# Deepening the phase A software pipeline: normalisation, rope, row scatter, query transpose and value copy moved to later slots

A Trainium2 kernel in raw Bass, reviewed for correctness before it was run.

## The reference

~~~python
import numpy as np
import jax
import jax.numpy as jnp
def _softmax(x, axis=-1):
    return jax.nn.softmax(x, axis=axis)
def _gelu(x):
    return jax.nn.gelu(x, approximate=True)
def _silu(x):
    return jax.nn.silu(x)
def _sigmoid(x):
    return jax.nn.sigmoid(x)
def _layernorm(x, axis=-1, eps=1e-05):
    m = jnp.mean(x, axis=axis, keepdims=True)
    v = jnp.var(x, axis=axis, keepdims=True)
    return (x - m) / jnp.sqrt(v + eps)
def _scatter_add(tgt, idx, src, axis=0):
    return tgt.at[idx].add(src)
def _segment_sum(src, seg, n):
    return jax.ops.segment_sum(src, seg, n)
kernel_name = 'mk_cond_resid_d4_seqx_r8_82753c'
def setup_inputs(seed: int=0):
    np.random.seed(seed)
    _w = jnp.asarray
    def _rec_inputs():
        import jax
        import jax.numpy as jnp
        _rk = jax.random.key(seed)
        x = -7.109e-05 + 0.9999 * jax.random.normal(jax.random.fold_in(_rk, 1), (128, 32, 256), jnp.float32)
        _lenS = 32 - jax.random.randint(jax.random.fold_in(_rk, 7), (128,), 0, max(1, 32 // 4) + 1, jnp.int32)
        _lenS2 = 32 - jax.random.randint(jax.random.fold_in(_rk, 8), (128,), 0, max(1, 32 // 4) + 1, jnp.int32)
        itok_B_1_198 = jax.random.randint(jax.random.fold_in(_rk, 11), (128,), 1, 199, jnp.int32)
        itok_Bx257_0_4111 = jax.random.randint(jax.random.fold_in(_rk, 12), (128, 257), 0, 514, jnp.int32)
        itok_B_37_3939 = jax.random.randint(jax.random.fold_in(_rk, 13), (128,), 37, 3940, jnp.int32)
        itok_B_0_7 = jax.random.randint(jax.random.fold_in(_rk, 14), (128,), 0, 8, jnp.int32)
        fside_8xS_0 = -0.00162727 + 0.0609077 * jax.random.normal(jax.random.fold_in(_rk, 15), (8, 32), jnp.float32)
        return (x, itok_B_1_198, itok_Bx257_0_4111, itok_B_37_3939, itok_B_0_7, fside_8xS_0)
    x, itok_B_1_198, itok_Bx257_0_4111, itok_B_37_3939, itok_B_0_7, fside_8xS_0 = _rec_inputs()
    def _L0_cond_setup():
        import jax, jax.numpy as jnp
        import numpy as np
        B, C, T = (128, 32, 256)
        S, D = (200, 32)
        key = jax.random.key(seed)
        k1, k2, k3 = jax.random.split(key, 3)
        x = jax.random.normal(k1, (B, C, T), dtype=jnp.float32)
        conditions = jax.random.randint(k2, (B,), 0, S, dtype=jnp.int64)
        weights = jax.random.normal(k3, (S, C, D), dtype=jnp.float32) / jnp.sqrt(jnp.float32(C))
        return {'x': x, 'conditions': conditions, 'weights': weights}
    _L0_cond_all = _L0_cond_setup()
    _L0_cond_in = {k: v for k, v in _L0_cond_all.items() if k in ('weights',)}
    del _L0_cond_all
    def _L1_cond_setup():
        import jax, jax.numpy as jnp
        import numpy as np
        H, G, HD = (8, 4, 32)
        GSZ = H // G
        BLOCK = 16
        WINDOW = 128
        SCALE = 256.0 ** (-0.5)
        EPS = 1e-06
        THETA = 10000.0
        B, T, D = (16, 4, 256)
        NBLK = 257
        def _rms(x, scale):
            var = jnp.mean(x * x, axis=-1, keepdims=True)
            return x * jax.lax.rsqrt(var + EPS) * (1.0 + scale)
        def _rope(x, pos):
            half = HD // 2
            inv = 1.0 / THETA ** (jnp.arange(half, dtype=jnp.float32) / half)
            ang = pos[:, :, None].astype(jnp.float32) * inv
            cos = jnp.cos(ang)[:, None, :, :]
            sin = jnp.sin(ang)[:, None, :, :]
            x1, x2 = (x[..., :half], x[..., half:])
            return jnp.concatenate([x1 * cos - x2 * sin, x2 * cos + x1 * sin], axis=-1)
        key = jax.random.key(seed)
        ks = jax.random.split(key, 10)
        inv_d = 1.0 / np.sqrt(D)
        return {'x': jax.random.normal(ks[0], (B, T, D), jnp.float32), 'Wq': jax.random.normal(ks[1], (H * HD, D), jnp.float32) * inv_d, 'Wk': jax.random.normal(ks[2], (G * HD, D), jnp.float32) * inv_d, 'Wv': jax.random.normal(ks[3], (G * HD, D), jnp.float32) * inv_d, 'Wo': jax.random.normal(ks[4], (D, H * HD), jnp.float32) * inv_d, 'q_norm_scale': jax.random.normal(ks[5], (HD,), jnp.float32) * 0.02, 'k_norm_scale': jax.random.normal(ks[6], (HD,), jnp.float32) * 0.02, 'k_blocks': jax.random.normal(ks[7], (B * NBLK, G, BLOCK, HD), jnp.float32), 'v_blocks': jax.random.normal(ks[8], (B * NBLK, G, BLOCK, HD), jnp.float32), 'block_tables': jnp.arange(B * NBLK, dtype=jnp.int32).reshape(B, NBLK), 'kv_lens': jax.random.randint(ks[9], (B,), 0, 512, dtype=jnp.int32)}
    _L1_cond_all = _L1_cond_setup()
    _L1_cond_in = {k: v for k, v in _L1_cond_all.items() if k in ('Wq', 'Wk', 'Wv', 'Wo', 'q_norm_scale', 'k_norm_scale', 'k_blocks', 'v_blocks')}
    del _L1_cond_all
    def _L2_cond_setup():
        import jax, jax.numpy as jnp
        import numpy as np
        B, C, D, T, N_SUBJECTS = (128, 32, 32, 256, 8)
        key = jax.random.key(seed)
        kx, ks, kw = jax.random.split(key, 3)
        x = jax.random.normal(kx, (B, C, T), dtype=jnp.float32)
        subjects = jax.random.randint(ks, (B,), 0, N_SUBJECTS, dtype=jnp.int64)
        weights = jax.random.normal(kw, (N_SUBJECTS, C, D), dtype=jnp.float32) * (1.0 / C ** 0.5)
        return {'x': x, 'subjects': subjects, 'weights': weights}
    _L2_cond_all = _L2_cond_setup()
    _L2_cond_in = {k: v for k, v in _L2_cond_all.items() if k in ('weights',)}
    del _L2_cond_all
    def _L3_cond_setup():
        import jax, jax.numpy as jnp
        import numpy as np
        B, C, T = (64, 32, 256)
        D, N = (32, 8)
        key = jax.random.key(seed)
        k_x, k_s, k_w, k_b = jax.random.split(key, 4)
        scale = 1.0 / np.sqrt(C)
        x = jax.random.normal(k_x, (B, C, T), dtype=jnp.float32)
        subjects = jax.random.randint(k_s, (B,), 0, N, dtype=jnp.int64)
        weights = jax.random.normal(k_w, (N, C, D), dtype=jnp.float32) * scale
        bias = jax.random.normal(k_b, (N, D), dtype=jnp.float32) * scale
        return {'x': x, 'subjects': subjects, 'weights': weights, 'bias': bias}
    _L3_cond_all = _L3_cond_setup()
    _L3_cond_in = {k: v for k, v in _L3_cond_all.items() if k in ('weights',)}
    del _L3_cond_all
    return {'x': x, 'itok_B_1_198': itok_B_1_198, 'itok_Bx257_0_4111': itok_Bx257_0_4111, 'itok_B_37_3939': itok_B_37_3939, 'itok_B_0_7': itok_B_0_7, 'fside_8xS_0': fside_8xS_0, 'L0_cond_weights': _L0_cond_in['weights'], 'L1_cond_Wq': _L1_cond_in['Wq'], 'L1_cond_Wk': _L1_cond_in['Wk'], 'L1_cond_Wv': _L1_cond_in['Wv'], 'L1_cond_Wo': _L1_cond_in['Wo'], 'L1_cond_q_norm_scale': _L1_cond_in['q_norm_scale'], 'L1_cond_k_norm_scale': _L1_cond_in['k_norm_scale'], 'L1_cond_k_blocks': _L1_cond_in['k_blocks'], 'L1_cond_v_blocks': _L1_cond_in['v_blocks'], 'L2_cond_weights': _L2_cond_in['weights'], 'L3_cond_weights': _L3_cond_in['weights']}
def reference(x, itok_B_1_198, itok_Bx257_0_4111, itok_B_37_3939, itok_B_0_7, fside_8xS_0, L0_cond_weights, L1_cond_Wq, L1_cond_Wk, L1_cond_Wv, L1_cond_Wo, L1_cond_q_norm_scale, L1_cond_k_norm_scale, L1_cond_k_blocks, L1_cond_v_blocks, L2_cond_weights, L3_cond_weights):
    import jax
    import jax.numpy as jnp
    def _L0_cond_ref(x, conditions, weights):
        import jax, jax.numpy as jnp
        import numpy as np
        B, C, T = (128, 32, 256)
        S, D = (200, 32)
        w = weights[conditions]
        return jnp.einsum('bct,bcd->bdt', x, w)
    def _L1_cond_ref(x, Wq, Wk, Wv, Wo, q_norm_scale, k_norm_scale, k_blocks, v_blocks, block_tables, kv_lens):
        import jax, jax.numpy as jnp
        import numpy as np
        H, G, HD = (8, 4, 32)
        GSZ = H // G
        BLOCK = 16
        WINDOW = 128
        SCALE = 256.0 ** (-0.5)
        EPS = 1e-06
        THETA = 10000.0
        B, T, D = (16, 4, 256)
        NBLK = 257
        def _rms(x, scale):
            var = jnp.mean(x * x, axis=-1, keepdims=True)
            return x * jax.lax.rsqrt(var + EPS) * (1.0 + scale)
        def _rope(x, pos):
            half = HD // 2
            inv = 1.0 / THETA ** (jnp.arange(half, dtype=jnp.float32) / half)
            ang = pos[:, :, None].astype(jnp.float32) * inv
            cos = jnp.cos(ang)[:, None, :, :]
            sin = jnp.sin(ang)[:, None, :, :]
            x1, x2 = (x[..., :half], x[..., half:])
            return jnp.concatenate([x1 * cos - x2 * sin, x2 * cos + x1 * sin], axis=-1)
        Bx, Tx, _ = x.shape
        q = jnp.einsum('btd,od->bto', x, Wq).reshape(Bx, Tx, H, HD).transpose(0, 2, 1, 3)
        k = jnp.einsum('btd,od->bto', x, Wk).reshape(Bx, Tx, G, HD).transpose(0, 2, 1, 3)
        v = jnp.einsum('btd,od->bto', x, Wv).reshape(Bx, Tx, G, HD).transpose(0, 2, 1, 3)
        q = _rms(q, q_norm_scale)
        k = _rms(k, k_norm_scale)
        pos = kv_lens[:, None] + jnp.arange(Tx, dtype=jnp.int32)
        q = _rope(q, pos)
        k = _rope(k, pos)
        slot = pos // BLOCK
        off = pos % BLOCK
        blk = jnp.take_along_axis(block_tables, slot, axis=1)
        k_blocks = k_blocks.at[blk, :, off, :].set(k.transpose(0, 2, 1, 3))
        v_blocks = v_blocks.at[blk, :, off, :].set(v.transpose(0, 2, 1, 3))
        k_all = k_blocks[block_tables].transpose(0, 2, 1, 3, 4).reshape(Bx, G, -1, HD)
        v_all = v_blocks[block_tables].transpose(0, 2, 1, 3, 4).reshape(Bx, G, -1, HD)
        S = k_all.shape[2]
        qg = q.reshape(Bx, G, GSZ, Tx, HD)
        scores = jnp.einsum('bghtd,bgsd->bghts', qg, k_all) * SCALE
        kpos = jnp.arange(S, dtype=jnp.int32)
        allowed = (kpos[None, None, :] <= pos[:, :, None]) & (kpos[None, None, :] > pos[:, :, None] - WINDOW)
        scores = jnp.where(allowed[:, None, None, :, :], scores, -jnp.inf)
        p = jax.nn.softmax(scores, axis=-1)
        o = jnp.einsum('bghts,bgsd->bghtd', p, v_all).reshape(Bx, H, Tx, HD)
        o = o.transpose(0, 2, 1, 3).reshape(Bx, Tx, H * HD)
        return jnp.einsum('bto,do->btd', o, Wo)
    def _L2_cond_ref(x, subjects, weights):
        import jax, jax.numpy as jnp
        import numpy as np
        B, C, D, T, N_SUBJECTS = (128, 32, 32, 256, 8)
        w = weights[subjects]
        out = jnp.einsum('bct,bcd->bdt', x, w)
        return out
    def _L3_cond_ref(x, subjects, weights, bias):
        import jax, jax.numpy as jnp
        import numpy as np
        B, C, T = (64, 32, 256)
        D, N = (32, 8)
        w = weights[subjects]
        b = bias[subjects]
        out = jnp.einsum('bct,bcd->bdt', x, w)
        out = out + b[:, :, None]
        return out
    x = x + _L0_cond_ref(x, itok_B_1_198, L0_cond_weights)
    x = x + _L1_cond_ref(x, L1_cond_Wq, L1_cond_Wk, L1_cond_Wv, L1_cond_Wo, L1_cond_q_norm_scale, L1_cond_k_norm_scale, L1_cond_k_blocks, L1_cond_v_blocks, itok_Bx257_0_4111, itok_B_37_3939)
    x = x + _L2_cond_ref(x, itok_B_0_7, L2_cond_weights)
    x = x + _L3_cond_ref(x, itok_B_0_7, L3_cond_weights, fside_8xS_0)
    return x
_drawn_inputs = setup_inputs
def setup_inputs(seed=0):
    import zlib
    import numpy as np
    out = dict(_drawn_inputs(seed))
    spreads = {}
    factors = {'fside_8xS_0': 3.405,
     'L1_cond_q_norm_scale': 8.0,
     'L1_cond_k_norm_scale': 64.0,
     'L1_cond_k_blocks': 3.406,
     'L1_cond_Wk': 2.989}
    for name, (base, spread) in spreads.items():
        noise = np.random.default_rng([zlib.crc32(name.encode()), seed]).standard_normal(out[name].shape)
        drawn = base * np.exp(spread * noise) if base else spread * noise
        out[name] = jnp.asarray(drawn.astype(out[name].dtype))
    for name, factor in factors.items():
        out[name] = (out[name] * factor).astype(out[name].dtype)
    return out
~~~

## The kernel before

This version passed the check below.

Parts that the change does not touch are left out, as marked.

~~~python
import math
from contextlib import ExitStack
import numpy as np
import concourse.bass as bass
from concourse import mybir
F32 = mybir.dt.float32
I32 = mybir.dt.int32
BF16 = mybir.dt.bfloat16
ALU = mybir.AluOpType
ACT = mybir.ActivationFunctionType
AX = mybir.AxisListType
P = 128
B, T, D = 128, 32, 256
H, G, HD = 8, 4, 32
GSZ = H // G
BLOCK, WINDOW = 16, 128
SUBJ = 8
EPS = 1e-6
TB = P // T
NT = B // TB
SPAN = WINDOW // BLOCK
NI = 3
SLOTS = SPAN + NI
JH = (SLOTS + 1) // 2
WS = 2 * JH
GB = 8
NG = B // GB
WP = GB * WS
WPX = (2 * GB - 1) * JH + 8
KEYS = WS * BLOCK
BE = G * BLOCK * HD
FAR = 1.0e6
MASKED = 2.0 ** 100
HEADS = H + G
QK = HEADS * HD
QKV = QK + G * HD
C_ID, C_BM, C_KAP, C_INV, C_IOTA, C_ITEM = 0, 128, 132, 132 + KEYS, 148 + KEYS, 148 + KEYS + 388
C_END = C_ITEM + NI
# ... lines 39 to 59 left out
def build(nc, x, conditions, tables, kv_lens, subjects, bias, w0, w2, w2t, w3, wqkv, wo, q_scale, k_scale,
          k_cache, v_cache, consts, out):
    NBLK = tables.shape[1]
    NCACHE = k_cache.shape[0]
    ctx = ExitStack()
    with ctx:
        def sb(name, shape, dt=F32):
            return ctx.enter_context(nc.sbuf_tensor(name, shape, dt))
        def sem(name):
            return ctx.enter_context(nc.semaphore(name))
        d_w = [nc.dram_tensor(f"d_w{k}", (B, T * T), F32).ap() for k in range(2)]
        d_w23 = nc.dram_tensor("d_w23", (SUBJ, T * T), F32).ap()
        d_item = nc.dram_tensor("d_item", (B, NI), F32).ap()
        d_m1 = nc.dram_tensor("d_m1", (P, P), F32).ap()
        d_m2 = nc.dram_tensor("d_m2", (P, P), F32).ap()
        d_win = nc.dram_tensor("d_win", (2, B, WS), F32).ap()
        new_rows = nc.dram_tensor("new_rows", (B * NI * BLOCK, 2 * G * HD), F32).ap()
        patched = [nc.dram_tensor(f"patched_{k}", (B * NI, BE), F32).ap() for k in "kv"]
# ... lines 78 to 81 left out
        wsubj = sb("wsubj", [T, 4, SUBJ, T])
        wqkv_sb = sb("wqkv_sb", [P, 2, QKV])
        wo_sb = sb("wo_sb", [P, GSZ, D])
        cst = sb("cst", [P, C_END])
        gain = sb("gain", [P, HEADS, HD])
        scales = sb("scales", [P, 2, HD])
        cos = sb("cos", [P, NT, HD // 2])
# ... lines 89 to 107 left out
        WORK = 10240
# ... lines 109 to 146 left out
        x1t = [cut(D).rearrange("p (c t) -> p c t", c=2) for _ in range(2)]
        sq = [cut(QK) for _ in range(2)]
        qn = [cut(QK) for _ in range(2)]
        qg = [cut(QK) for _ in range(2)]
        ra = [cut(QK) for _ in range(2)]
        rb = [cut(QK) for _ in range(2)]
        qkvr = [cut(QKV) for _ in range(4)]
        st = [cut(3 * HEADS) for _ in range(2)]
        at[0] = 0
        qs = [cut(GB * GSZ * T) for _ in range(2)]
# ... lines 157 to 186 left out
        ps = [ctx.enter_context(nc.psum_tensor(f"ps{k}", [P, 512], F32)) for k in range(8)]
# ... lines 188 to 206 left out
        s_wbd, s_l0, s_x1, s_xc, s_xt, s_xtc, s_qkv = (sem(n) for n in ("mix0_ready", "mix0_done", "x1_ready", "x1_kept", "x1_transposed", "x1t_ready", "qkv_done"))
        s_sq, s_v, s_ss, s_st, s_rc, s_qn, s_qg, s_ra, s_rb, s_qr, s_qt, s_qtc = (sem(n) for n in (
            "squares", "v_copied", "square_sums", "norms", "norm_recips", "normed", "gained", "rope_cos", "rope_sin",
            "qk_ready", "q_transposed", "qt_ready"))
        s_scat = [sem(f"rows_scattered{k}") for k in range(4)]
        s_stage = [sem(f"new_rows_loaded{k}") for k in range(2)]
        s_addk, s_addv, s_patched = sem("k_patched"), sem("v_patched"), sem("patched_stored")
# ... lines 214 to 225 left out
        s_pz, s_ri, s_bi = sem("probs_cleared"), sem("row_indices"), sem("window_indices")
        psl, psx, psq, psqt = ps[0:2], ps[2:4], ps[4:6], ps[6:8]
        pss, pspt, pskv = ps[0:4], ps[4], ps[5]
        pso, psot = ps[6], ps[7][:, 0:256]
# ... lines 230 to 236 left out
        A_UN = 4
        NU = NG * GB
# ... lines 239 to 256 left out
        def window_columns(bank):
            a = bank[:, 0:4 * WPX].rearrange("p (o m) -> p o m", o=4)
            lap = a[:, :, 0:8].unsqueeze(1).broadcast_to([P, 2 * GB, 4, 8])
            return bass.AP(tensor=lap.tensor, offset=lap.offset, ap=[lap.ap[0], [JH, 2 * GB], lap.ap[2], lap.ap[3]])
        @block.sync
        def _(sp):
            sp.dma_start(kv_i, kv_lens.unsqueeze(1)).then_inc(s_kv, 16)
            sp.dma_start(con_i, conditions.unsqueeze(1)).then_inc(s_cs, 16)
            sp.dma_start(sub_i, subjects.unsqueeze(1)).then_inc(s_cs, 16)
            sp.dma_start(tab_i, tables).then_inc(s_tab, 16)
            sp.wait_ge(s_early, 1)
# ... lines 268 to 299 left out
            for k in range(4):
                sp.wait_ge(s_scat[k], 16 * (NT // 4))
            for w in range(2 * NI):
                s, h = w // 2, w % 2
# ... lines 304 to 318 left out
                if c % 4 == 1:
                    n, b = 4 * i + (c - 9) // 4, ((c - 9) // 4) % 2
                    if valid(n, NT):
                        wait_first(sp, s_x4, n + 1, s_passed[1])
                        sp.dma_start(outv[n], x4[b]).then_inc(s_out[b], 16)
            run_b(sp, b_slot)
            for k in range(2):
                sp.wait_ge(s_out[k], 16 * (NT // 2))
        @block.gpsimd
        def _(pool):
            pool.wait_ge(s_cs, 32)
            pool.indirect_dma_start(out=biasg, out_offset=None, in_=bias,
                                    in_offset=bass.IndirectOffsetOnAxis(ap=sub_i, axis=0),
                                    bounds_check=SUBJ - 1, oob_is_err=False).then_inc(s_biasg, 16)
            pool.indirect_dma_start(out=xmix[:, :], out_offset=None, in_=w0.rearrange("n c d -> n (c d)"),
                                    in_offset=bass.IndirectOffsetOnAxis(ap=con_i, axis=0),
                                    bounds_check=w0.shape[0] - 1, oob_is_err=False).then_inc(s_mixg[0], 16)
            pool.memset(m2, 0.0).then_inc(s_mz, 1)
            pool.memset(zero_row, 0.0).then_inc(s_zero, 1)
            pool.memset(ones, 1.0).then_inc(s_ones, 1)
            def expand(dst, src, sm):
                nc.gpsimd.tensor_tensor(dst.rearrange("p (b d) -> p b d", b=TB),
                                        src.unsqueeze(1).broadcast_to([P, TB, T]),
                                        bmask.unsqueeze(2).broadcast_to([P, TB, T]), ALU.mult).then_inc(sm, 1)
            def a_slot(i, c):
                k = A_UN * i + c - 4
                if valid(k, NT):
                    b = (c - 4) % 2
                    pool.wait_ge(s_qn, k + 1)
                    wait(pool, s_rb, k - 1)
                    wait(pool, s_ra, k - 1)
                    nc.gpsimd.tensor_tensor(qg[b], qn[b], gain[:, :, :].rearrange("p h d -> p (h d)"), ALU.mult).then_inc(s_qg, 1)
                k = A_UN * i + c + 1
                if valid(k, NT):
                    wait(pool, s_l0, k - 1)
                    expand(wbd[(c + 1) % 2], wc[0][:, k, :], s_wbd)
                k = A_UN * i + c - 5
                if valid(k, NT):
                    r = (c - 5) % 4
                    pool.wait_ge(s_qr, k + 1)
                    pool.wait_ge(s_v, k + 1)
                    if isinstance(k, int) and k == 0:
                        pool.wait_ge(s_w23d, 16)
                        pool.wait_ge(s_mixd[0], 16)
                        pool.indirect_dma_start(out=xmix[:, :], out_offset=None, in_=d_w23,
                                                in_offset=bass.IndirectOffsetOnAxis(ap=sub_i, axis=0),
                                                bounds_check=SUBJ - 1, oob_is_err=False).then_inc(s_mixg[1], 16)
                        pool.wait_ge(s_zeroed, 48)
                        pool.wait_ge(s_tidx, 1)
                    wait(pool, s_scat[r], 16 * (i + (c - 9) // 4 + 1))
                    nc.gpsimd.tensor_copy(rowi[:, r:r + 1], toki[:, bass.ds(k, 1)]).then_inc(s_ri, 1)
                    wait_first(pool, s_ri, k + 1, s_passed[0])
                    pool.indirect_dma_start(out=new_rows,
                                            out_offset=bass.IndirectOffsetOnAxis(ap=rowi[:, r:r + 1], axis=0),
                                            in_=qkvr[r][:, H * HD:QKV], in_offset=None,
                                            bounds_check=B * NI * BLOCK - 1, oob_is_err=False).then_inc(s_scat[r], 16)
                    if isinstance(k, int) and 1 <= k <= 2 * NI:
                        e, f = (k - 1) // 2, (k - 1) % 2
                        pool.wait_ge(s_blki, 1)
                        pool.indirect_dma_start(out=arena[:, e, f], out_offset=None, in_=cachev[f],
                                                in_offset=bass.IndirectOffsetOnAxis(ap=blk_i[:, e:e + 1], axis=0),
                                                bounds_check=NCACHE - 1, oob_is_err=False).then_inc(s_itemg, 16)
            pool.wait_ge(s_mix[0], 16)
            pool.wait_ge(s_gain, 1)
            expand(wbd[0], wc[0][:, 0, :], s_wbd)
            for n in range(3 * A_UN):
                a_slot(n // A_UN, n % A_UN)
            with pool.Fori(3, NT // A_UN - 1) as i:
                for c in range(A_UN):
                    a_slot(i, c)
            for n in range(NT - A_UN, NT + 6):
                a_slot(n // A_UN, n % A_UN)
            for w in range(2 * NI):
                s, h = w // 2, w % 2
                pool.wait_ge(s_stage[w % 2], 16 * (w // 2 + 1))
                pool.wait_ge(s_masked, 4 * NI)
                o = arena[:, s, 1].rearrange("p (g o d) -> p g o d", g=G, o=BLOCK)[:, :, 8 * h:8 * h + 8, :]
                nc.gpsimd.tensor_tensor(o, o, stage[:, w % 2, :, G * HD:2 * G * HD]
                                        .rearrange("p o (g d) -> p g o d", g=G), ALU.add).then_inc(s_addv, 1)
            def b_slot(i, c):
                if c % GB == 0:
                    g, par = 2 * i + c // GB + 2, (c // GB) % 2
                    if valid(g, NG):
                        if isinstance(g, int) and g < 2:
                            pool.wait_ge(s_patched, 32 * NI)
                        wait(pool, s_kvt, GB * (g - 1))
# ... lines 405 to 437 left out
        def _(dve):
# ... lines 439 to 456 left out
            v.tensor_scalar(ft, iota(T), f_f, None, ALU.add)
            v.tensor_scalar(low_f, s_f, float(-BLOCK), float(WINDOW - 1), ALU.mult, ALU.add)
            link(v.tensor_scalar(sidx, iota(SLOTS), s_f, float(-SPAN), ALU.add, ALU.add))
            for h in range(GSZ):
# ... lines 461 to 466 left out
            for j in range(SLOTS):
                lag(v.scalar_tensor_tensor((pick, chosen[:, 0:NBLK])[j % 2], iota(NBLK), sidx[:, j:j + 1], tab_f,
                                           ALU.is_equal, ALU.mult, accum_out=blk[:, j:j + 1]))
            dve.wait_ge(s_dve, steps[0])
            link(v.tensor_copy(blk_i, blk[:, SPAN:SLOTS]))
# ... lines 472 to 475 left out
            link(v.tensor_scalar(tmp48, iota(NI * BLOCK), f_f, None, ALU.is_ge))
            v.scalar_tensor_tensor(cov, iota(NI * BLOCK), f32_f, tmp48, ALU.is_lt, ALU.mult)
            v.tensor_scalar(fmask, iota(BLOCK), f_f, None, ALU.is_equal)
            dve.wait_ge(s_scl, 32)
            v.tensor_scalar(gain[:, 0:H, :], scales[:, 0].unsqueeze(1).broadcast_to([P, H, HD]),
                            1.0, 256.0 ** -0.5, ALU.add, ALU.mult)
            link(v.tensor_scalar(gain[:, H:HEADS, :], scales[:, 1].unsqueeze(1).broadcast_to([P, G, HD]),
                                 1.0, None, ALU.add))
            v.sem_inc(s_gain, 1)
# ... lines 485 to 488 left out
            for s in range(NI):
                ins = v.scalar_tensor_tensor(later[:, s], iota(B * NI), cst[:, C_ITEM + s:C_ITEM + s + 1], same[:, s],
                                             ALU.is_lt, ALU.mult)
            link(ins)
            v.sem_inc(s_pairs, 1)
            dve.wait_ge(s_mt, 1)
            link(v.tensor_copy(t1[:, :], ps[3][:, 0:P]))
            link(v.tensor_tensor(ang, t1[:, 0:NT].unsqueeze(2).broadcast_to([P, NT, HD // 2]),
                                 inv.unsqueeze(1).broadcast_to([P, NT, HD // 2]), ALU.mult))
            magic = 1.5 * 2.0 ** 23
            c1 = 6.28125
            c2 = float(np.float32(math.floor((2 * math.pi - c1) * 2.0 ** 21) / 2.0 ** 21))
            c3 = float(np.float32(2 * math.pi - c1 - c2))
            link(v.tensor_scalar(turn, ang, 1.0 / (2 * math.pi), magic, ALU.mult, ALU.add))
            link(v.tensor_scalar(turn, turn, magic, None, ALU.subtract))
            for cc in (c1, c2, c3):
                link(v.scalar_tensor_tensor(ang, turn, -cc, ang, ALU.mult, ALU.add))
            lim = 3.1415925
            link(v.tensor_scalar(ang, ang, -lim, lim, ALU.max, ALU.min))
            link(v.scalar_tensor_tensor(turn, ang, -1.0, ang, ALU.mult, ALU.max))
            link(v.tensor_scalar(turn, turn, -1.0, math.pi / 2, ALU.mult, ALU.add))
            v.sem_inc(s_red, 1)
            dve.wait_ge(s_w23p, 1)
# ... lines 512 to 516 left out
            dve.wait_ge(s_cnt, 1)
            v.scalar_tensor_tensor(wins, ps[0][:, 0:48], 0.0, cov, ALU.is_equal, ALU.mult)
            v.tensor_scalar(keep, ps[1][:, 0:48], 0.0, None, ALU.is_equal)
            link(v.scalar_tensor_tensor(last_num, ps[2][:, 0:B * NI], 0.0, iota(B * NI, 1), ALU.is_equal, ALU.mult))
            v.sem_inc(s_counted, 1)
            for j in range(SLOTS):
                lag(v.scalar_tensor_tensor((chosen, spread[:, 0:B * NI])[j % 2], item_row, blk[:, j:j + 1], last_num,
                                           ALU.is_equal, ALU.mult, accum_out=rep[:, j:j + 1]))
            dve.wait_ge(s_dve, steps[0])
            v.memset(p_win.rearrange("p k j -> p (k j)"), FAR)
            v.tensor_scalar(hit, rep, 0.0, None, ALU.is_gt)
            v.tensor_scalar(base, rep[:, SPAN:SLOTS], float(BLOCK), -float(BLOCK) - FAR, ALU.mult, ALU.add)
            link(v.tensor_scalar(miss, rep, 0.0, None, ALU.is_equal))
            v.scalar_tensor_tensor(p_win[:, 0, 0:SLOTS], hit, FAR, blk, ALU.mult, ALU.add)
            for s in range(NI):
                v.scalar_tensor_tensor(cell[:, 16 * s:16 * s + 16], iota(BLOCK), base[:, s:s + 1],
                                       wins[:, 16 * s:16 * s + 16], ALU.add, ALU.mult)
            link(v.scalar_tensor_tensor(miss, miss, FAR, rep, ALU.mult, ALU.add))
            v.tensor_scalar(p_win[:, 1, 0:SLOTS], miss, -1.0, None, ALU.add)
            lap = cell[:, 0:T].unsqueeze(2).broadcast_to([P, T, BLOCK])
            lap = bass.AP(tensor=lap.tensor, offset=lap.offset, ap=[lap.ap[0], lap.ap[1], [1, BLOCK]])
            link(v.tensor_tensor(spread.rearrange("p (t f) -> p t f", f=BLOCK), lap,
                                 fmask.unsqueeze(1).broadcast_to([P, T, BLOCK]), ALU.mult))
            link(v.tensor_reduce(p_tok, spread.rearrange("p (t f) -> p t f", f=BLOCK), AX.X, ALU.add))
            link(v.tensor_scalar(p_tok, p_tok, FAR, None, ALU.add))
            v.sem_inc(s_pack, 1)
            def late_indices():
                dve.wait_ge(s_mt, 2)
                link(v.tensor_copy(t2[:, :], ps[7][:, 0:P]))
                v.tensor_copy(toki[:, :], t2[:, 0:NT])
                v.tensor_scalar(bounds[:, :, 0], t1[:, 32:96], MASKED, None, ALU.mult)
                v.tensor_copy(wini[:, :, :].rearrange("p k n -> p (k n)"), t2[:, 96:96 + 2 * NG])
                link(v.tensor_scalar(bounds[:, :, 1], t2[:, 32:96], 1.0, MASKED, ALU.add, ALU.mult))
                link(v.tensor_tensor(bounds[:, :, 2], bounds[:, :, 0], bounds[:, :, 1], ALU.subtract))
                v.sem_inc(s_tidx, 1)
            def mask_items(m):
                s, k, h = m // 4, (m // 2) % 2, m % 2
                if m == 0:
                    dve.wait_ge(s_itemg, 32 * NI)
                o = arena[:, s, k].rearrange("p (g o d) -> p g o d", g=G, o=BLOCK)[:, 2 * h:2 * h + 2]
                mask = keep[:, 16 * s:16 * s + 16].unsqueeze(1).broadcast_to([P, 2, BLOCK])
                v.tensor_tensor(o, o, mask.unsqueeze(3).broadcast_to([P, 2, BLOCK, HD]), ALU.mult).then_inc(s_masked, 1)
            def a_slot(i, c):
                k = A_UN * i + c
                if isinstance(k, int) and k == 3:
                    late_indices()
                if isinstance(k, int) and NT - 4 <= k < NT + 2:
                    mask_items(2 * (k - NT + 4))
                    mask_items(2 * (k - NT + 4) + 1)
                if valid(k, NT):
                    dve.wait_ge(s_l0, k + 1)
                    wait(dve, s_xt, k - 1)
                    wait(dve, s_xc, k - 1)
                    v.tensor_tensor(x1s[c % 2], psl[c % 2][:, 0:D], xall[:, k, :], ALU.add).then_inc(s_x1, 1)
                k = A_UN * i + c - 3
                b = (c - 3) % 2
                if valid(k, NT):
                    dve.wait_ge(s_sq, k + 1)
                    v.tensor_reduce(st[b][:, 0:HEADS], sq[b].rearrange("p (h d) -> p h d", d=HD), AX.X, ALU.add).then_inc(s_ss, 1)
                k = A_UN * i + c - 4
                b, r = (c - 4) % 2, (c - 4) % 4
                if valid(k, NT):
                    q4 = qg[b].rearrange("p (h e d) -> p h e d", e=2, d=HD // 2)
                    sw = bass.AP(tensor=q4.tensor, offset=q4[:, :, 1].offset, ap=[q4.ap[0], q4.ap[1], [-(HD // 2), 2], q4.ap[3]])
                    b4 = rb[b].rearrange("p (h e d) -> p h e d", e=2, d=HD // 2)
                    sn = sin[:, k].unsqueeze(1).broadcast_to([P, HEADS, 2, HD // 2])
                    cs = cos[:, k, :].unsqueeze(1).broadcast_to([P, 2 * HEADS, HD // 2])
                    dve.wait_ge(s_qg, k + 1)
                    if isinstance(k, int) and k == 0:
                        dve.wait_ge(s_trig, 3)
                    wait(dve, s_qr, k - 1)
                    v.tensor_tensor(b4, sw, sn, ALU.mult).then_inc(s_rb, 1)
                    v.tensor_tensor(ra[b].rearrange("p (h d) -> p h d", d=HD // 2), qg[b].rearrange("p (h d) -> p h d", d=HD // 2),
                                    cs, ALU.mult).then_inc(s_ra, 1)
                    dve.wait_ge(s_rb, k + 1)
                    dve.wait_ge(s_ra, k + 1)
                    wait(dve, s_scat[r], 16 * (i + (c - 8) // 4 + 1))
                    wait(dve, s_qt, k - 3)
                    v.tensor_tensor(qkvr[r][:, 0:QK], ra[b], rb[b], ALU.add).then_inc(s_qr, 1)
                k = A_UN * i + c - 3
                b = (c - 3) % 2
                if valid(k, NT):
                    dve.wait_ge(s_st, k + 1)
                    v.reciprocal(st[b][:, 2 * HEADS:3 * HEADS], st[b][:, HEADS:2 * HEADS]).then_inc(s_rc, 1)
                    dve.wait_ge(s_rc, k + 1)
                    wait(dve, s_qg, k - 1)
                    v.tensor_tensor(qn[b].rearrange("p (h d) -> p h d", d=HD),
                                    psq[b][:, 0:QK].rearrange("p (h d) -> p h d", d=HD),
                                    st[b][:, 2 * HEADS:3 * HEADS].unsqueeze(2).broadcast_to([P, HEADS, HD]),
                                    ALU.mult).then_inc(s_qn, 1)
            for n in range(3 * A_UN):
                a_slot(n // A_UN, n % A_UN)
            with dve.Fori(3, NT // A_UN - 1) as i:
                for c in range(A_UN):
                    a_slot(i, c)
            for n in range(NT - A_UN, NT + 6):
                a_slot(n // A_UN, n % A_UN)
            for w in range(2 * NI):
                s, h = w // 2, w % 2
                dve.wait_ge(s_stage[w % 2], 16 * (w // 2 + 1))
                dve.wait_ge(s_masked, 4 * NI)
                o = arena[:, s, 0].rearrange("p (g o d) -> p g o d", g=G, o=BLOCK)[:, :, 8 * h:8 * h + 8, :]
                v.tensor_tensor(o, o, stage[:, w % 2, :, 0:G * HD].rearrange("p o (g d) -> p g o d", g=G),
                                ALU.add).then_inc(s_addk, 1)
            def b_slot(i, c):
                U = 16 * i + c + 1
                b = (c + 1) % 2
                if valid(U, NU):
                    dve.wait_ge(s_mk, 2 * (4 * i + (c + 1) // 4) + 2)
                    wait(dve, s_e, U - 1)
                    wait_first(dve, s_s, GB * i + (c + 1) // 2 + 1, s_passed[2])
                    for q in range(2):
                        v.tensor_tensor_reduce(smx[b][:, q], pss[(c + 1) % 4][:, KEYS * q:KEYS * (q + 1)],
                                               msk[((c + 1) // 4) % 2][:, KEYS * q:KEYS * (q + 1)], -1.0, MASKED * 256,
                                               ALU.add, ALU.min, accum_out=nmax[b][:, q:q + 1]).then_inc(s_sm, 1)
                w = c % GB
                g, par = 2 * i + c // GB + 1, (c // GB + 1) % 2
                if valid(g, NG) and w >= 4:
                    dve.wait_ge(s_kvt, GB * g + w + 1)
                    wait(dve, s_pv, GB * (g - 1))
                    v.transpose(vkeys[:, par, :, HD * (w - 4):HD * (w - 3)], window_columns(pskv)).then_inc(s_vc, 1)
                if c % 4 == 0:
                    n, b = 4 * i + c // 4 - 1, (c // 4 - 1) % 2
                    if valid(n, NT):
                        dve.wait_ge(s_e, 4 * n + 4)
                        v.reciprocal(rinv[b], rsum[b]).then_inc(s_rl, 1)
                U = 16 * i + c
                b = c % 2
# ... lines 645 to 648 left out
                if c % 4 == 0:
                    n, b = 4 * i + c // 4 - 1, (c // 4 - 1) % 2
                    if valid(n, NT):
# ... lines 652 to 654 left out
                        for e in range(2):
                            r = slice(64 * e, 64 * e + 64)
                            v.tensor_tensor(on[b][r].rearrange("p (g d) -> p g d", g=2 * G),
                                            pso[r].rearrange("p (g e d) -> p g e d", g=2 * G, e=2)[:, :, e],
                                            rinv[b][r].unsqueeze(2).broadcast_to([64, 2 * G, HD]), ALU.mult).then_inc(s_on, 1)
                if c % 4 == 0:
                    n, b = 4 * i + (c - 8) // 4, ((c - 8) // 4) % 2
# ... lines 662 to 684 left out
                        v.tensor_tensor(x2[b], psw[0], xall[:, bass.ds(n, 1), :].rearrange("p a d -> p (a d)"), ALU.add).then_inc(s_x2, 1)
            run_b(dve, b_slot)
        @block.scalar
        def _(act):
            a = nc.scalar
            act.dma_start(cst[:, :], consts).then_inc(s_cst, 16)
            act.dma_start(scales[:, 0], q_scale.partition_broadcast(P)).then_inc(s_scl, 16)
            act.dma_start(scales[:, 1], k_scale.partition_broadcast(P)).then_inc(s_scl, 16)
            for k, w in enumerate((w2, w2t, w3)):
                act.dma_start(wsubj[:, k], w.rearrange("s c d -> c s d")).then_inc(s_wsubj, 16)
            act.dma_start(xall[:, 0:NT // 4, :], xv[:, 0:NT // 4, :]).then_inc(s_x[0], 16)
            act.dma_start(wqkv_sb[:, :, :], wqkv).then_inc(s_wts, 16)
            act.dma_start(wo_sb[:, :, :], wo).then_inc(s_wts, 16)
            act.wait_ge(s_itemrow, 16)
            act.wait_ge(s_mix[0], 16)
            act.wait_ge(s_zero, 1)
            for s in range(NI):
                act.dma_start(rowsv[s], zero_row.unsqueeze(1).broadcast_to([P, BLOCK, 2 * G * HD])).then_inc(s_zeroed, 16)
            act.dma_start(xall[:, NT // 4:NT // 2, :], xv[:, NT // 4:NT // 2, :]).then_inc(s_x[1], 16)
            act.wait_ge(s_red, 1)
            a.activation(sin[:, :, 0], ang, ACT.Sin, scale=-1.0).then_inc(s_trig, 1)
            act.wait_ge(s_trig, 1)
            a.activation(sin[:, :, 1], ang, ACT.Sin).then_inc(s_trig, 1)
            a.activation(cos[:, :, :], turn, ACT.Sin).then_inc(s_trig, 1)
            def a_slot(i, c):
                k = A_UN * i + c
                if valid(k, NT):
                    act.wait_ge(s_x1, k + 1)
                    a.copy(xall[:, k, :], x1s[c % 2]).then_inc(s_xc, 1)
                k = A_UN * i + c - 1
                b = (c - 1) % 2
                if valid(k, NT):
                    act.wait_ge(s_xt, k + 1)
                    wait(act, s_qkv, k - 1)
                    a.copy(x1t[b], psx[b][:, 0:D].rearrange("p (c t) -> p c t", c=2)).then_inc(s_xtc, 1)
                k = A_UN * i + c - 3
                b = (c - 3) % 2
                if valid(k, NT):
                    act.wait_ge(s_ss, k + 1)
                    wait(act, s_rc, k - 1)
                    a.activation(st[b][:, HEADS:2 * HEADS], st[b][:, 0:HEADS], ACT.Sqrt, bias=eps_c, scale=1.0 / HD).then_inc(s_st, 1)
                k = A_UN * i + c - 2
                b, r = (c - 2) % 2, (c - 2) % 4
                if valid(k, NT):
                    act.wait_ge(s_qkv, k + 1)
                    wait(act, s_ss, k - 1)
                    a.activation(sq[b], psq[b][:, 0:QK], ACT.Square).then_inc(s_sq, 1)
                    wait(act, s_scat[r], 16 * (i + (c - 6) // 4 + 1))
                    a.copy(qkvr[r][:, QK:QKV], psq[b][:, QK:QKV]).then_inc(s_v, 1)
                k = A_UN * i + c - 5
                b = (c - 5) % 2
                if valid(k, NT):
                    act.wait_ge(s_qt, k + 1)
                    a.copy(qt[:, k].rearrange("p b h t -> p h b t"),
                           psqt[b][:, 0:GSZ * P].rearrange("p (h b t) -> p h b t", h=GSZ, b=TB)).then_inc(s_qtc, 1)
            for n in range(3 * A_UN):
                a_slot(n // A_UN, n % A_UN)
            with act.Fori(3, NT // A_UN - 1) as i:
                for c in range(A_UN):
                    a_slot(i, c)
            for n in range(NT - A_UN, NT + 6):
                a_slot(n // A_UN, n % A_UN)
            act.wait_ge(s_pz, 2)
            def b_slot(i, c):
                w = c % GB
                g, par = 2 * i + c // GB + 1, (c // GB + 1) % 2
                if valid(g, NG) and w < 4:
                    act.wait_ge(s_kvt, GB * g + w + 1)
                    wait(act, s_kd[(par + 1) % 2], 256 * (i + 1))
                    a.copy(ka[:, w].rearrange("p (m o j) -> p m o j", m=2 * GB, o=4),
                           pskv[:, 0:4 * WPX].rearrange("p (o m) -> p o m", o=4)[:, :, 0:WP]
                           .rearrange("p o (m j) -> p m o j", j=JH)).then_inc(s_kc, 1)
                U = 16 * i + c
                b = c % 2
                if valid(U, NU) and b == 1:
                    act.wait_ge(s_pt, U + 1)
                    wait(act, s_pv, U - 1)
                    a.copy(pts[b].rearrange("p g k -> p (g k)"), pspt[:, :]).then_inc(s_pc[1], 1)
                U = 16 * i + c + 1
                b = (c + 1) % 2
                if valid(U, NU):
                    n, g = 4 * i + (c + 1) // 4, (c + 1) % G
                    act.wait_ge(s_sm, 2 * U + 2)
                    wait(act, s_pt, U - 1)
                    wait(act, s_rl, n - 1)
                    for q in range(2):
                        e = a.activation(prob[b][:, q].rearrange("p h (o j) -> p (h o) j", j=8)[:, :, 0:JH],
# ... lines 772 to 775 left out
                if c % 4 == 1:
                    n, b = 4 * i + (c - 5) // 4, ((c - 5) // 4) % 2
                    if valid(n, NT):
                        act.wait_ge(s_ot, n + 1)
                        wait(act, s_wo, n - 1)
                        a.copy(ot[b], psot.rearrange("p (b h t) -> p h b t", b=TB, h=GSZ)).then_inc(s_oc, 1)
            run_b(act, b_slot)
        @block.tensor
        def _(pe):
# ... lines 785 to 798 left out
            pe.wait_ge(s_ones, 1)
            for r in range(NI):
                last = mm(ps[2][:, 0:B * NI], ones, later[:, r], start=(r == 0), stop=(r == NI - 1))
            last.then_inc(s_cnt, 1)
            pe.wait_ge(s_wts, 32)
            pe.wait_ge(s_x[0], 16)
            pe.wait_ge(s_counted, 1)
            def a_slot(i, c):
                k = A_UN * i + c
                b = c % 2
                if isinstance(k, int) and k == 2:
                    pe.wait_ge(s_m, 48)
                    nc.tensor.transpose(ps[7][:, 0:P], m2, ident).then_inc(s_mt, 1)
                if isinstance(k, int) and k == NT // 4:
                    pe.wait_ge(s_x[1], 16)
                    pe.wait_ge(s_x[2], 16)
                if valid(k, NT):
                    pe.wait_ge(s_wbd, k + 1)
                    wait(pe, s_x1, k - 1)
                    mm(psl[b][:, 0:D], wbd[b], xall[:, k, :], start=True, stop=True).then_inc(s_l0, 1)
                k = A_UN * i + c - 1
                b = (c - 1) % 2
                if valid(k, NT):
                    pe.wait_ge(s_x1, k + 1)
                    wait(pe, s_xtc, k - 1)
                    nc.tensor.transpose(psx[b][:, 0:P], x1s[b][:, 0:P], ident)
                    nc.tensor.transpose(psx[b][:, P:2 * P], x1s[b][:, P:2 * P], ident).then_inc(s_xt, 1)
                k = A_UN * i + c - 2
                b = (c - 2) % 2
                if valid(k, NT):
                    pe.wait_ge(s_xtc, k + 1)
                    wait(pe, s_qn, k - 1)
                    wait(pe, s_v, k - 1)
                    for d in range(2):
                        last = mm(psq[b][:, :], x1t[b][:, d], wqkv_sb[:, d, :], start=(d == 0), stop=(d == 1))
                    last.then_inc(s_qkv, 1)
                k = A_UN * i + c - 5
                b, r = (c - 5) % 2, (c - 5) % 4
                if valid(k, NT):
                    pe.wait_ge(s_qr, k + 1)
                    wait(pe, s_qtc, k - 1)
                    if isinstance(k, int) and k == 1:
                        pe.wait_ge(s_tidx, 1)
                    q = qkvr[r][:, 0:H * HD].rearrange("p (h e) -> p h e", h=GSZ)
                    for h in range(GSZ):
                        last = nc.tensor.transpose(psqt[b][:, P * h:P * (h + 1)], q[:, h], ident)
                    last.then_inc(s_qt, 1)
            for n in range(3 * A_UN):
                a_slot(n // A_UN, n % A_UN)
            with pe.Fori(3, NT // A_UN - 1) as i:
                for c in range(A_UN):
                    a_slot(i, c)
            for n in range(NT - A_UN, NT + 6):
                a_slot(n // A_UN, n % A_UN)
            pe.wait_ge(s_qtc, NT)
            def keys_of(r, q, bb):
                return ktr[r:r + HD, q, 2 * bb:2 * bb + 2]
            def b_slot(i, c):
                if c % 2 == 0:
                    V = GB * i + c // 2 + 1
                    if valid(V, NU // 2):
                        q = ((c + 2) // GB) % 2
                        g8 = 2 * i + (c + 2) // GB
                        pe.wait_ge(s_qs, g8 + 1)
                        pe.wait_ge(s_kd[q], 256 * (i + (c + 2) // 16 + 1))
                        wait(pe, s_sm, 4 * (V - 1))
                        for k in range(2):
                            for u in range(2):
                                for e in range(2):
                                    r = HD * ((c + 2 + u) % G)
                                    bb = TB * (((c + 2) % GB) // 4) + 2 * k + e
                                    last = mm(pss[(c + 2 + u) % 4][64 * e:64 * e + 64, KEYS * k:KEYS * (k + 1)],
                                              qs[q][r:r + HD, 64 * bb:64 * bb + 64],
                                              keys_of(r, q, bb), start=True, stop=True)
# ... lines 873 to 889 left out
                U = 16 * i + c
# ... lines 891 to 897 left out
                U = 16 * i + c - 1
# ... lines 899 to 934 left out
def kernel(**inputs):
# ... lines 936 to 939 left out
    wqkv = np.concatenate([a["L1_cond_Wq"].reshape(G, GSZ, HD, D).transpose(1, 0, 2, 3).reshape(H * HD, D), a["L1_cond_Wk"], a["L1_cond_Wv"]], 0).T
    wqkv = wqkv.reshape(2, P, QKV).transpose(1, 0, 2)
    wo = a["L1_cond_Wo"].T.reshape(G, GSZ, HD, D).transpose(0, 2, 1, 3).reshape(P, GSZ, D)
    arrays = {
# ... lines 944 to 952 left out
    args = [nc.dram_tensor(k, v.shape, _mybir.dt.from_np(v.dtype), kind="ExternalInput").ap() for k, v in arrays.items()]
    out = nc.dram_tensor("out", (B, T, D), F32, kind="ExternalOutput").ap()
# ... lines 955 to 958 left out
~~~

## The change

The change gives the phase A pipeline one more slot between the square-root norm and its users. DVE now starts each slot with the reciprocal and normalisation of token tile `n-4`. Rope then runs at lag 5, and the row scatter, query transpose and its copy run at lag 6. ScalarE copies the value columns at lag 3. Buffer parities and the `s_scat` thresholds move with their stages, so each engine should mostly wait on work finished in an earlier slot.

~~~diff
--- before.py
+++ after.py
@@ -351,11 +351,11 @@
                 k = A_UN * i + c + 1
                 if valid(k, NT):
                     wait(pool, s_l0, k - 1)
                     expand(wbd[(c + 1) % 2], wc[0][:, k, :], s_wbd)
-                k = A_UN * i + c - 5
-                if valid(k, NT):
-                    r = (c - 5) % 4
+                k = A_UN * i + c - 6
+                if valid(k, NT):
+                    r = (c - 6) % 4
                     pool.wait_ge(s_qr, k + 1)
                     pool.wait_ge(s_v, k + 1)
                     if isinstance(k, int) and k == 0:
                         pool.wait_ge(s_w23d, 16)
@@ -364,9 +364,9 @@
                                                 in_offset=bass.IndirectOffsetOnAxis(ap=sub_i, axis=0),
                                                 bounds_check=SUBJ - 1, oob_is_err=False).then_inc(s_mixg[1], 16)
                         pool.wait_ge(s_zeroed, 48)
                         pool.wait_ge(s_tidx, 1)
-                    wait(pool, s_scat[r], 16 * (i + (c - 9) // 4 + 1))
+                    wait(pool, s_scat[r], 16 * (i + (c - 10) // 4 + 1))
                     nc.gpsimd.tensor_copy(rowi[:, r:r + 1], toki[:, bass.ds(k, 1)]).then_inc(s_ri, 1)
                     wait_first(pool, s_ri, k + 1, s_passed[0])
                     pool.indirect_dma_start(out=new_rows,
                                             out_offset=bass.IndirectOffsetOnAxis(ap=rowi[:, r:r + 1], axis=0),
@@ -556,8 +556,19 @@
                 o = arena[:, s, k].rearrange("p (g o d) -> p g o d", g=G, o=BLOCK)[:, 2 * h:2 * h + 2]
                 mask = keep[:, 16 * s:16 * s + 16].unsqueeze(1).broadcast_to([P, 2, BLOCK])
                 v.tensor_tensor(o, o, mask.unsqueeze(3).broadcast_to([P, 2, BLOCK, HD]), ALU.mult).then_inc(s_masked, 1)
             def a_slot(i, c):
+                k = A_UN * i + c - 4
+                b = (c - 4) % 2
+                if valid(k, NT):
+                    dve.wait_ge(s_st, k + 1)
+                    v.reciprocal(st[b][:, 2 * HEADS:3 * HEADS], st[b][:, HEADS:2 * HEADS]).then_inc(s_rc, 1)
+                    dve.wait_ge(s_rc, k + 1)
+                    wait(dve, s_qg, k - 1)
+                    v.tensor_tensor(qn[b].rearrange("p (h d) -> p h d", d=HD),
+                                    psq[b][:, 0:QK].rearrange("p (h d) -> p h d", d=HD),
+                                    st[b][:, 2 * HEADS:3 * HEADS].unsqueeze(2).broadcast_to([P, HEADS, HD]),
+                                    ALU.mult).then_inc(s_qn, 1)
                 k = A_UN * i + c
                 if isinstance(k, int) and k == 3:
                     late_indices()
                 if isinstance(k, int) and NT - 4 <= k < NT + 2:
@@ -572,10 +583,10 @@
                 b = (c - 3) % 2
                 if valid(k, NT):
                     dve.wait_ge(s_sq, k + 1)
                     v.tensor_reduce(st[b][:, 0:HEADS], sq[b].rearrange("p (h d) -> p h d", d=HD), AX.X, ALU.add).then_inc(s_ss, 1)
-                k = A_UN * i + c - 4
-                b, r = (c - 4) % 2, (c - 4) % 4
+                k = A_UN * i + c - 5
+                b, r = (c - 5) % 2, (c - 5) % 4
                 if valid(k, NT):
                     q4 = qg[b].rearrange("p (h e d) -> p h e d", e=2, d=HD // 2)
                     sw = bass.AP(tensor=q4.tensor, offset=q4[:, :, 1].offset, ap=[q4.ap[0], q4.ap[1], [-(HD // 2), 2], q4.ap[3]])
                     b4 = rb[b].rearrange("p (h e d) -> p h e d", e=2, d=HD // 2)
@@ -589,22 +600,11 @@
                     v.tensor_tensor(ra[b].rearrange("p (h d) -> p h d", d=HD // 2), qg[b].rearrange("p (h d) -> p h d", d=HD // 2),
                                     cs, ALU.mult).then_inc(s_ra, 1)
                     dve.wait_ge(s_rb, k + 1)
                     dve.wait_ge(s_ra, k + 1)
-                    wait(dve, s_scat[r], 16 * (i + (c - 8) // 4 + 1))
+                    wait(dve, s_scat[r], 16 * (i + (c - 9) // 4 + 1))
                     wait(dve, s_qt, k - 3)
                     v.tensor_tensor(qkvr[r][:, 0:QK], ra[b], rb[b], ALU.add).then_inc(s_qr, 1)
-                k = A_UN * i + c - 3
-                b = (c - 3) % 2
-                if valid(k, NT):
-                    dve.wait_ge(s_st, k + 1)
-                    v.reciprocal(st[b][:, 2 * HEADS:3 * HEADS], st[b][:, HEADS:2 * HEADS]).then_inc(s_rc, 1)
-                    dve.wait_ge(s_rc, k + 1)
-                    wait(dve, s_qg, k - 1)
-                    v.tensor_tensor(qn[b].rearrange("p (h d) -> p h d", d=HD),
-                                    psq[b][:, 0:QK].rearrange("p (h d) -> p h d", d=HD),
-                                    st[b][:, 2 * HEADS:3 * HEADS].unsqueeze(2).broadcast_to([P, HEADS, HD]),
-                                    ALU.mult).then_inc(s_qn, 1)
             for n in range(3 * A_UN):
                 a_slot(n // A_UN, n % A_UN)
             with dve.Fori(3, NT // A_UN - 1) as i:
                 for c in range(A_UN):
@@ -717,23 +717,23 @@
                     act.wait_ge(s_xt, k + 1)
                     wait(act, s_qkv, k - 1)
                     a.copy(x1t[b], psx[b][:, 0:D].rearrange("p (c t) -> p c t", c=2)).then_inc(s_xtc, 1)
                 k = A_UN * i + c - 3
-                b = (c - 3) % 2
-                if valid(k, NT):
+                b, r = (c - 3) % 2, (c - 3) % 4
+                if valid(k, NT):
+                    wait(act, s_scat[r], 16 * (i + (c - 7) // 4 + 1))
+                    a.copy(qkvr[r][:, QK:QKV], psq[b][:, QK:QKV]).then_inc(s_v, 1)
                     act.wait_ge(s_ss, k + 1)
                     wait(act, s_rc, k - 1)
                     a.activation(st[b][:, HEADS:2 * HEADS], st[b][:, 0:HEADS], ACT.Sqrt, bias=eps_c, scale=1.0 / HD).then_inc(s_st, 1)
                 k = A_UN * i + c - 2
-                b, r = (c - 2) % 2, (c - 2) % 4
+                b = (c - 2) % 2
                 if valid(k, NT):
                     act.wait_ge(s_qkv, k + 1)
                     wait(act, s_ss, k - 1)
                     a.activation(sq[b], psq[b][:, 0:QK], ACT.Square).then_inc(s_sq, 1)
-                    wait(act, s_scat[r], 16 * (i + (c - 6) // 4 + 1))
-                    a.copy(qkvr[r][:, QK:QKV], psq[b][:, QK:QKV]).then_inc(s_v, 1)
-                k = A_UN * i + c - 5
-                b = (c - 5) % 2
+                k = A_UN * i + c - 6
+                b = (c - 6) % 2
                 if valid(k, NT):
                     act.wait_ge(s_qt, k + 1)
                     a.copy(qt[:, k].rearrange("p b h t -> p h b t"),
                            psqt[b][:, 0:GSZ * P].rearrange("p (h b t) -> p h b t", h=GSZ, b=TB)).then_inc(s_qtc, 1)
@@ -831,10 +831,10 @@
                     wait(pe, s_v, k - 1)
                     for d in range(2):
                         last = mm(psq[b][:, :], x1t[b][:, d], wqkv_sb[:, d, :], start=(d == 0), stop=(d == 1))
                     last.then_inc(s_qkv, 1)
-                k = A_UN * i + c - 5
-                b, r = (c - 5) % 2, (c - 5) % 4
+                k = A_UN * i + c - 6
+                b, r = (c - 6) % 2, (c - 6) % 4
                 if valid(k, NT):
                     pe.wait_ge(s_qr, k + 1)
                     wait(pe, s_qtc, k - 1)
                     if isinstance(k, int) and k == 1:
~~~

## The check

The check is the build for the chip, then a run in the instruction-level simulator with its race detector on. The run must end, and the outputs must be finite and agree with the reference within bounds. The ways it can end:

A. it passes
B. a data race: two accesses to the same memory (SBUF, PSUM or DRAM) that nothing orders, a PSUM bank conflict among them
C. a semaphore race: a wait that different increments can meet, or an increment or clear that is not ordered with a wait and can change what the wait sees
D. deadlock or hang: instructions wait on each other for ever, whether the build finds the cycle, the simulator stops, or the run times out
E. NaN or inf turns up in an output or on the way
F. wrong values: finite, but they differ from the reference by more than the check allows
G. a read of memory that was never written or still holds another tile's data, or an access out of bounds
H. the build refuses the kernel: no space, an operand or instruction that the hardware rules do not allow, or a check of the builder such as low-precision accumulation
I. the chip stops the program with an error

## The review, before the run

Constants: `TB` = 4, `NT` = 32, `A_UN` = 4, `NI` = 3. Slots 0..11 are unrolled with Python integers, slots 12..27 run in `Fori(3, 7)` with a runtime `i`, and slots 28..37 are unrolled again. The deepest lag is now 6, so slot 37 handles k = 31 and no tile is lost at the tail.

**Found safe**
- `rowi` and scatter: k = 4i+c-6, and the previous user is k-4 = 4i+c-10. `16 * (i + (c - 10) // 4 + 1)` is its exact count. At c = 0 both sides give i-2 scatters.
- `qkvr[r][:, 0:QK]`: rope at lag 5 waits for scatter k-4 through `(c - 9) // 4`, and for the transpose through `wait(dve, s_qt, k - 3)`.
- `qkvr[r][:, QK:QKV]`: the copy at lag 3 uses `(c - 7) // 4`, which is right. It has no `s_qkv` wait of its own, but the square of the same k waited for it one slot earlier on the same engine.
- `psq[b]`: the matmul waits for `s_qn` and `s_v` at k-1, which covers every reader of k-2. The value copy still precedes the Sqrt that releases DVE through `s_st`, so the bank order is as before.
- `st`, `sq`, `qn`, `qg`, `ra`, `rb`: two buffers each, and every writer still follows the reader of k-2. For `st[b][:, 0:HEADS]`, DVE waited for `s_st` at k-1 in slot k+2, before the reduce of slot k+3.
- `ps[7]`: transpose k = 1 falls in slot 7 with parity 1, and its `s_tidx` wait remains.
- Cycles within a slot: DVE slot n needs Sqrt(n-4) and Square(n-3) from ACT slot n-1, QG(n-5) from Pool slot n-1, and L0(n) from PE slot n. L0(n) depends only on earlier slots. Pool's QG(n-4) needs the normalisation that opens DVE slot n. No ring is formed.
- Numerics and shapes are unchanged, because the same operations run on the same operands.

**Least trusted: work tied to an integer k inside the moved Pool block**

The scatter block also issues the cache-item gathers: `if isinstance(k, int) and 1 <= k <= 2 * NI:`. It needs k = 1..6, one gather for each of three items and two caches, and each adds 16 to `s_itemg`.

At lag 5 the unrolled prologue, `for n in range(3 * A_UN)`, ended at slot 11 with k = 6. All six gathers were just covered, giving 96.

At lag 6, slot 11 gives k = 5. The tile k = 6 belongs to slot 12, which is the first slot of the `Fori`. There `k` is an expression of a runtime register, so `isinstance(k, int)` is false and nothing is emitted. The epilogue starts at k = 22, outside the range. The gather with e = 2, f = 1 is therefore never issued, and the prologue length did not change.

The final value of `s_itemg` is 5 × 16 = 80. DVE in slot 28 calls `mask_items(0)`, which executes `dve.wait_ge(s_itemg, 32 * NI)`, a wait for 96. The earlier version supplied exactly 96 from these gathers, and the diff adds no other increment.

DVE stops there for good. X1(28) is never produced, so PE, ACT and Pool stall behind `s_x1`, `s_qn` and `s_qr`. SP stalls on the final `s_scat` counts.

The unloaded part of `arena` is not read first, because the masking multiply sits behind this wait. Nothing in the reordered slots before 28 shows a race that would be reported earlier. The unseen helpers `wait` and `wait_first` are a remaining uncertainty.

Chances: A 2%, B 2%, C 1%, D 93%, E 0%, F 1%, G 1%, H 0%, I 0%.

Forecast: D

## The result

The version deadlocked.

~~~text
DeadlockException: Deadlock detected!
simulate(): machine quiescent with 8 timeline(s) still parked — deadlock:
  core 0 I-1510: parked on SemWait { wait: SyncWait { sync_type: semaphore, id: 120, ant_name: Some("item_blocks_gathered"), wait_mode: sem_ge_imm, wait_value: Some(96), wait_reg: None }, receive_overhead_ns: 7 }
  core 0 I-1511: parked on DeviceAcquire { device: Engine { engine: DVE, component: WAIT_STAGE }, role: OTHER, parts: DeviceParts { mask: 65535, mode: 0 } }
  core 0 I-1514: parked on DeviceAcquire { device: Engine { engine: DVE, component: WAIT_STAGE }, role: OTHER, parts: DeviceParts { mask: 65535, mode: 0 } }
  core 0 I-2978: parked on SemWait { wait: SyncWait { sync_type: semaphore, id: 147, ant_name: Some("x1_ready"), wait_mode: sem_ge_imm, wait_value: Some(29), wait_reg: None }, receive_overhead_ns: 8 }
  core 0 I-2980: parked on DeviceAcquire { device: Engine { engine: Activation, component: WAIT_STAGE }, role: OTHER, parts: DeviceParts { mask: 65535, mode: 0 } }
  core 0 I-3952: parked on SemWait { wait: SyncWait { sync_type: semaphore, id: 147, ant_name: Some("x1_ready"), wait_mode: sem_ge_imm, wait_value: Some(29), wait_reg: None }, receive_overhead_ns: 12 }
  core 0 I-643: parked on SemWait { wait: SyncWait { sync_type: semaphore, id: 157, ant_name: Some("normed"), wait_mode: sem_ge_imm, wait_value: Some(26), wait_reg: None }, receive_overhead_ns: 8 }
  core 0 I-90: parked on SemWait { wait: SyncWait { sync_type: semaphore, id: 164, ant_name: Some("rows_scattered0"), wait_mode: sem_ge_imm, wait_value: Some(128), wait_reg: None }, receive_overhead_ns: 0 }
  The program has branches, so an instruction said to be still to come may never run.
  Core 0: DVE is stuck at I-1510 (TensorTensor, kernel.py:558): item_blocks_gathered (Sem120) is 80 and must be >= 96. Everything found on this core that adds to it has run; PL I-489 (DMACopy, kernel.py:378) is the last in program order.
  Core 0: PL is stuck at I-643 (EventSemaphore, just before kernel.py:350): normed (Sem157) is 25 and must be >= 26. DVE I-1531 (TensorTensor, kernel.py:567) would add 1, but comes 13 instructions after I-1510, where DVE is stuck; 6 more instructions would add to it.
  Core 0: PE is stuck at I-3952 (EventSemaphore, just before kernel.py:824): x1_ready (Sem147) is 28 and must be >= 29. DVE I-1515 (TensorTensor, kernel.py:581) would add 1, but comes 3 instructions after I-1510, where DVE is stuck; 3 more instructions would add to it.
[cut]
~~~

## The repair

A later version passed the same check. Against the failing version:

~~~diff
--- before.py
+++ after.py
@@ -366,20 +366,20 @@
                         pool.wait_ge(s_zeroed, 48)
                         pool.wait_ge(s_tidx, 1)
                     wait(pool, s_scat[r], 16 * (i + (c - 10) // 4 + 1))
                     nc.gpsimd.tensor_copy(rowi[:, r:r + 1], toki[:, bass.ds(k, 1)]).then_inc(s_ri, 1)
                     wait_first(pool, s_ri, k + 1, s_passed[0])
                     pool.indirect_dma_start(out=new_rows,
                                             out_offset=bass.IndirectOffsetOnAxis(ap=rowi[:, r:r + 1], axis=0),
                                             in_=qkvr[r][:, H * HD:QKV], in_offset=None,
                                             bounds_check=B * NI * BLOCK - 1, oob_is_err=False).then_inc(s_scat[r], 16)
-                    if isinstance(k, int) and 1 <= k <= 2 * NI:
-                        e, f = (k - 1) // 2, (k - 1) % 2
+                    if isinstance(k, int) and k < 2 * NI:
+                        e, f = k // 2, k % 2
                         pool.wait_ge(s_blki, 1)
                         pool.indirect_dma_start(out=arena[:, e, f], out_offset=None, in_=cachev[f],
                                                 in_offset=bass.IndirectOffsetOnAxis(ap=blk_i[:, e:e + 1], axis=0),
                                                 bounds_check=NCACHE - 1, oob_is_err=False).then_inc(s_itemg, 16)
             pool.wait_ge(s_mix[0], 16)
             pool.wait_ge(s_gain, 1)
             expand(wbd[0], wc[0][:, 0, :], s_wbd)
             for n in range(3 * A_UN):
                 a_slot(n // A_UN, n % A_UN)
~~~

## Why

**The fault.** Two pieces of Pool's `a_slot` stopped agreeing. The change moved the scatter block from `k = A_UN * i + c - 5` to `k = A_UN * i + c - 6`. The cache-item gathers sit inside that block, under `if isinstance(k, int) and 1 <= k <= 2 * NI:`. With `NI` = 3 they need k = 1 to 6 as Python integers, one gather for each pair of item and cache. Each gather adds 16 to `s_itemg`.

Only the unrolled slots have integer k. The prologue `for n in range(3 * A_UN)` runs slots 0 to 11.

- At lag 5, slot 11 is k = 6, so six gathers are emitted, in slots 6 to 11: 6 × 16 = 96.
- At lag 6, slot 11 is k = 5, so five are emitted, in slots 7 to 11: 5 × 16 = 80.

Tile 6 now belongs to slot 12, the first of `pool.Fori(3, NT // A_UN - 1)`. There `i` is a runtime value, `isinstance(k, int)` is false, and the loop body holds no gather. The epilogue starts at slot 28 with k = 22, outside the condition.

**How the message arises.** The five gathers come early in Pool's code, in the prologue. The waiter comes much later on DVE, in slot 28. It is `mask_items(0)`, which executes `dve.wait_ge(s_itemg, 32 * NI)`, a wait for 96, before that slot's x1 addition. No engine holds the missing increment, because no such instruction exists. The tool says so: "item_blocks_gathered (Sem120) is 80 and must be >= 96. Everything found on this core that adds to it has run".

The other parked engines follow from DVE stopping in slot 28.

- The normalisation at the top of slot 28 handled k = 24, so `normed` is 25. Pool, at its k = 25 gain multiply in slot 29, needs 26.
- The x1 addition for k = 28 comes after `mask_items` in the same slot, so `x1_ready` stays at 28. PE's transpose stage and ScalarE need 29.
- The timeline parked on `rows_scattered0` wants 128, which is 16 × `NT // 4`, the count SP waits for after phase A.

**The repair.** The condition becomes `if isinstance(k, int) and k < 2 * NI:` and the indices become `e, f = k // 2, k % 2`. Now k = 0 to 5 carry the gathers. At lag 6 those are again slots 6 to 11, the same slots as in the version that passed. The six (e, f) pairs are the same as before, and `s_itemg` reaches 96.

Both lines are needed. With the old index formula, k = 0 would give e = -1, and the pair (2, 1) would never be loaded.

This is a cure. DVE's wait and its threshold are untouched, and the missing load of `arena[:, 2, 1]` is really issued. Lowering the wait to 80 would only have let the mask multiply run on a block never loaded (not run).

The repair changes nothing else, and the repaired version passed. The moved norm, rope, transpose and value-copy stages and the new `s_scat` thresholds were therefore not the cause.

**Not settled.** The line that names `s_itemg` is left out. The tie to `item_blocks_gathered` rests on the value 96 and on kernel.py:378 and 558, which count out to the gather and the mask multiply. The body of `valid` is also left out; the repaired condition relies on it to exclude negative k. Unrolling `A_UN` more prologue slots on Pool and starting its `Fori` at 4 may be another way out (not run); one extra slot alone would not fit, since the loop advances `A_UN` slots at a time from slot 12.

## On a chip

Yes: the sixth gather is absent from the program itself, so on a chip DVE would wait for 96 on a semaphore that stops at 80, and the run would hang. This rests on the code's counts and on the Trainium skill's page "Debugging Trainium Hangs", which names unsatisfiable semaphore waits as a cause of kernel hangs; no chip run is shown.

## The review in hindsight

The forecast was right, and so was the cause. The deciding step was to look past the moved stage's own buffers to the one-off work that rides on its integer k. The review set the range `1 <= k <= 2 * NI` against the last unrolled slot at the new lag: "At lag 6, slot 11 gives k = 5." From there 5 × 16 = 80 against `32 * NI` = 96 is plain arithmetic, and both numbers appear in the tool's message. It also placed the stop correctly, in slot 28 at `mask_items(0)`, before X1(28).

One detail of the aftermath is not borne out. The review wrote that "PE, ACT and Pool stall behind `s_x1`, `s_qn` and `s_qr`". The eight timelines listed include waits on `x1_ready` and `normed`, and none on `qk_ready`. Pool reaches its `s_qn` wait for k = 25 in slot 29 before that slot's scatter block, and PE stops at its transpose stage. This does not touch the verdict.

## What to carry to other kernels

When a pipeline stage moves to a different lag, recount every piece of work guarded by `isinstance(k, int)` inside it: the integers available are fixed by the unrolled slots, and the range shifts with the lag. Set the range the guard needs against the first and last integer k of the prologue and epilogue, because work that falls into a runtime loop is dropped without a build error. Then multiply the emitted count by its increment and compare it with each wait on that semaphore, even where neither wait nor increment appears in the diff.
